# Layer-norm statistics reworked: epsilon added on the Vector engine, reciprocal root taken in place on GpSimd, negated-mean and separate rstd tiles and their GpSimd waits removed

A Trainium2 kernel in raw Bass, reviewed for correctness before it was run.

## The reference

~~~python
import numpy as np
import jax
import jax.numpy as jnp
def _softmax(x, axis=-1):
    return jax.nn.softmax(x, axis=axis)
def _gelu(x):
    return jax.nn.gelu(x, approximate=True)
def _silu(x):
    return jax.nn.silu(x)
def _sigmoid(x):
    return jax.nn.sigmoid(x)
def _layernorm(x, axis=-1, eps=1e-05):
    m = jnp.mean(x, axis=axis, keepdims=True)
    v = jnp.var(x, axis=axis, keepdims=True)
    return (x - m) / jnp.sqrt(v + eps)
def _scatter_add(tgt, idx, src, axis=0):
    return tgt.at[idx].add(src)
def _segment_sum(src, seg, n):
    return jax.ops.segment_sum(src, seg, n)
kernel_name = 'mk_seq_preln_d1_jaxref_r8_76c04f'
def setup_inputs(seed: int=0):
    np.random.seed(seed)
    _w = jnp.asarray
    def _L0_attn_setup():
        import jax, jax.numpy as jnp
        import numpy as np
        D_MODEL = 128
        H = 16
        DH = D_MODEL // H
        WIN = 7
        PAD = WIN // 2
        B, L = (2, 512)
        key = jax.random.key(seed)
        ks = jax.random.split(key, 12)
        s = lambda k, shape: jax.random.normal(k, shape, dtype=jnp.float32) * 0.02
        return {'x': jax.random.normal(ks[0], (B, L, D_MODEL), dtype=jnp.float32), 'wq': s(ks[1], (D_MODEL, D_MODEL)), 'wk': s(ks[2], (D_MODEL, D_MODEL)), 'wv': s(ks[3], (D_MODEL, D_MODEL)), 'wo': s(ks[4], (D_MODEL, D_MODEL)), 'bo': s(ks[5], (D_MODEL,)), 'cw1': s(ks[6], (H, 32, 1)), 'cb1': s(ks[7], (H, 32)), 'cw2': s(ks[8], (H, 32, 32)), 'cb2': s(ks[9], (H, 32)), 'cw3': s(ks[10], (H, 1, 32)), 'cb3': s(ks[11], (H, 1))}
    _L0_attn_in = _L0_attn_setup()
    def _L0_ffn_setup():
        import jax, jax.numpy as jnp
        import numpy as np
        HIDDEN = 128
        FFN = 512
        NUM_EXPERTS = 8
        TOP_K = 2
        BATCH, SEQ = (2, 256)
        key = jax.random.key(seed)
        ks = jax.random.split(key, 6)
        s_h = 1.0 / np.sqrt(HIDDEN)
        s_f = 1.0 / np.sqrt(FFN)
        return {'hidden_states': jax.random.normal(ks[0], (BATCH, SEQ, HIDDEN), jnp.float32), 'gate_w': jax.random.uniform(ks[1], (HIDDEN, NUM_EXPERTS), jnp.float32, -s_h, s_h), 'gate_b': jax.random.uniform(ks[2], (NUM_EXPERTS,), jnp.float32, -s_h, s_h), 'w1': jax.random.uniform(ks[3], (NUM_EXPERTS, HIDDEN, FFN), jnp.float32, -s_h, s_h), 'w3': jax.random.uniform(ks[4], (NUM_EXPERTS, HIDDEN, FFN), jnp.float32, -s_h, s_h), 'w2': jax.random.uniform(ks[5], (NUM_EXPERTS, FFN, HIDDEN), jnp.float32, -s_f, s_f)}
    _L0_ffn_in = _L0_ffn_setup()
    _d = {'L0_attn_x': _L0_attn_in['x'], 'L0_attn_wq': _L0_attn_in['wq'], 'L0_attn_wk': _L0_attn_in['wk'], 'L0_attn_wv': _L0_attn_in['wv'], 'L0_attn_wo': _L0_attn_in['wo'], 'L0_attn_bo': _L0_attn_in['bo'], 'L0_attn_cw1': _L0_attn_in['cw1'], 'L0_attn_cb1': _L0_attn_in['cb1'], 'L0_attn_cw2': _L0_attn_in['cw2'], 'L0_attn_cb2': _L0_attn_in['cb2'], 'L0_attn_cw3': _L0_attn_in['cw3'], 'L0_attn_cb3': _L0_attn_in['cb3'], 'L0_ffn_gate_w': _L0_ffn_in['gate_w'], 'L0_ffn_gate_b': _L0_ffn_in['gate_b'], 'L0_ffn_w1': _L0_ffn_in['w1'], 'L0_ffn_w3': _L0_ffn_in['w3'], 'L0_ffn_w2': _L0_ffn_in['w2']}
    _x0 = _d['L0_attn_x']
    _d['L0_attn_x'] = jax.random.normal(jax.random.fold_in(jax.random.key(seed), 1), (4, 1024, 128), dtype=_x0.dtype)
    del _x0
    return _d
def reference(L0_attn_x, L0_attn_wq, L0_attn_wk, L0_attn_wv, L0_attn_wo, L0_attn_bo, L0_attn_cw1, L0_attn_cb1, L0_attn_cw2, L0_attn_cb2, L0_attn_cw3, L0_attn_cb3, L0_ffn_gate_w, L0_ffn_gate_b, L0_ffn_w1, L0_ffn_w3, L0_ffn_w2):
    def _L0_attn_ref(x, wq, wk, wv, wo, bo, cw1, cb1, cw2, cb2, cw3, cb3):
        import jax, jax.numpy as jnp
        import numpy as np
        D_MODEL = 128
        H = 16
        DH = D_MODEL // H
        WIN = 7
        PAD = WIN // 2
        B, L = (2, 512)
        b, l, d = x.shape
        def heads(w):
            return (x @ w.T).reshape(b, l, H, DH).transpose(0, 2, 1, 3)
        Q, K, V = (heads(wq), heads(wk), heads(wv))
        Kp = jnp.pad(K, ((0, 0), (0, 0), (PAD, PAD), (0, 0)))
        Vp = jnp.pad(V, ((0, 0), (0, 0), (PAD, PAD), (0, 0)))
        idx = jnp.arange(l)[:, None] + jnp.arange(WIN)[None, :]
        Kw = Kp[:, :, idx]
        Vw = Vp[:, :, idx]
        scores = jnp.einsum('bhld,bhlwd->bhlw', Q, Kw) / np.float32(np.sqrt(DH))
        attn = jax.nn.softmax(scores, axis=-1)
        pos = jnp.linspace(0.0, 1.0, WIN, dtype=jnp.float32)[:, None]
        gelu = lambda z: jax.nn.gelu(z, approximate=False)
        h = gelu(jnp.einsum('wi,hji->hwj', pos, cw1) + cb1[:, None, :])
        h = gelu(jnp.einsum('hwi,hji->hwj', h, cw2) + cb2[:, None, :])
        cwt = (jnp.einsum('hwi,hji->hwj', h, cw3) + cb3[:, None, :])[..., 0]
        conn = jax.nn.softmax(cwt, axis=-1)[None, :, None, :]
        fw = attn * conn
        fw = fw / (fw.sum(axis=-1, keepdims=True) + 1e-09)
        out = jnp.einsum('bhlw,bhlwd->bhld', fw, Vw)
        out = out.transpose(0, 2, 1, 3).reshape(b, l, d)
        return out @ wo.T + bo
    def _L0_ffn_ref(hidden_states, gate_w, gate_b, w1, w3, w2):
        import jax, jax.numpy as jnp
        import numpy as np
        HIDDEN = 128
        FFN = 512
        NUM_EXPERTS = 8
        TOP_K = 2
        BATCH, SEQ = (2, 256)
        B, S, D = hidden_states.shape
        T = B * S
        x = hidden_states.reshape(T, D)
        logits = x @ gate_w + gate_b
        probs = jax.nn.softmax(logits.astype(jnp.float32), axis=-1)
        top_w, top_idx = jax.lax.top_k(probs, TOP_K)
        top_w = top_w / jnp.sum(top_w, axis=-1, keepdims=True)
        combine = jnp.zeros((T, NUM_EXPERTS), jnp.float32)
        combine = combine.at[jnp.arange(T)[:, None], top_idx].set(top_w)
        combine = combine.astype(x.dtype)
        h = jax.nn.silu(jnp.einsum('td,edf->tef', x, w1)) * jnp.einsum('td,edf->tef', x, w3)
        out_e = jnp.einsum('tef,efd->ted', h, w2)
        out = jnp.einsum('ted,te->td', out_e, combine)
        return out.reshape(B, S, D)
    x = L0_attn_x
    x = x + _L0_attn_ref(_layernorm(x, axis=-1), L0_attn_wq, L0_attn_wk, L0_attn_wv, L0_attn_wo, L0_attn_bo, L0_attn_cw1, L0_attn_cb1, L0_attn_cw2, L0_attn_cb2, L0_attn_cw3, L0_attn_cb3)
    x = x + _L0_ffn_ref(_layernorm(x, axis=-1), L0_ffn_gate_w, L0_ffn_gate_b, L0_ffn_w1, L0_ffn_w3, L0_ffn_w2)
    return x
_drawn_inputs = setup_inputs
def setup_inputs(seed=0):
    import zlib
    import numpy as np
    out = dict(_drawn_inputs(seed))
    spreads = {}
    factors = {'L0_attn_wq': 8.0,
     'L0_attn_wk': 8.0,
     'L0_attn_wv': 2.694,
     'L0_attn_cw1': 64.0,
     'L0_attn_cb1': 64.0,
     'L0_attn_cw2': 64.0,
     'L0_attn_cb2': 64.0,
     'L0_attn_cw3': 64.0,
     'L0_ffn_gate_b': 3.245,
     'L0_attn_cb3': 8.0}
    for name, (base, spread) in spreads.items():
        noise = np.random.default_rng([zlib.crc32(name.encode()), seed]).standard_normal(out[name].shape)
        drawn = base * np.exp(spread * noise) if base else spread * noise
        out[name] = jnp.asarray(drawn.astype(out[name].dtype))
    for name, factor in factors.items():
        out[name] = (out[name] * factor).astype(out[name].dtype)
    return out
~~~

## The kernel before

This version passed the check below.

Parts that the change does not touch are left out, as marked.

~~~python
import numpy as np
from contextlib import ExitStack
import concourse.bass as bass
from concourse import mybir
P = 128
F32 = mybir.dt.float32
F32R = mybir.dt.float32r
BF16 = mybir.dt.bfloat16
I32 = mybir.dt.int32
U32 = mybir.dt.uint32
ALU = mybir.AluOpType
ACT = mybir.ActivationFunctionType
AX = mybir.AxisListType
H = 16
DH = P // H
WIN = 7
PAD = WIN // 2
WH = WIN * H
EPS = 1e-5
RING = 8
def build(nc, x, wqT, wkT, wvT, woT, bo, conn_in, gate_w, gate_b, w1, w3, w2, ident_in, heads_in, spread_in, iota_in, count_in, reset_in, out):
    B, L, D = x.shape
    T = B * L
    E, _, F = w1.shape
    FC = F // P
    CH = 512
    NT = CH // P
    NC = T // CH
    CPS = L // CH
    TILES = T // P
    CI = 32
# ... lines 32 to 34 left out
    K = 2
    SLOTS = -(-(K * T // P + E - 1) // RING) * RING
    ROW = D + K
    token_rows = nc.dram_tensor("token_rows", (T + P, ROW), F32).ap()
    token_tiles = token_rows.rearrange("(n p) d -> p n d", p=P)
    with ExitStack() as ctx:
        def sb(name, shape, dt=F32):
            return ctx.enter_context(nc.sbuf_tensor(name, shape, dt))
        def bank(name):
            return ctx.enter_context(nc.psum_tensor(name, [P, 512], F32))
        def sem(name):
            return ctx.enter_context(nc.semaphore(name))
        x_tok = sb("x_tok", [P, TILES, D])
        KV = B * (L + 2 * PAD)
        attn_mem = sb("attn_mem", [P, 2 * KV + 3 * CH])
# ... lines 50 to 72 left out
        NCI = conn_in.shape[1]
        w_raw_mem = sb("w_raw_mem", [P, 4 * F])
        w_raw, = share(w_raw_mem, [(P, 4, F)])
        conn_p, count_w = share(w_raw_mem, [(WH, NCI), (P, 2, P)])
        products = sb("products", [P, 3 * CH])
        prod, = share(products, [(P, 3, CH)])
        upto, ahead, passed, empty, from_tile, from_part, second, token = share(
            products, [(P, E, TILES), (P, E, TILES), (1, SLOTS, E)] + [(P, SLOTS)] * 5)
        values = sb("values", [P, 4 * CH])
        pv, = share(values, [(P, 4, CH)])
        y = share(values, [(P, D)] * RING)
        xn_mem = sb("xn_mem", [P, max(2 * NT * D, RING * ROW)])
        xn, = share(xn_mem, [(P, 2, NT, D)])
        xg = share(xn_mem, [(P, ROW)] * RING)
        soft_a, soft_b = (sb(f"soft_{n}", [P, 2 * F]) for n in "ab")
        sil, = share(soft_a, [(P, 2, F)])
        shifted, expd = share(soft_a, [(P, NT, WH)] * 2)
        spread_raw, = share(soft_a, [(WH, WIN, P)])
        hid, = share(soft_b, [(P, 2, F)])
        weighted, fw = share(soft_b, [(P, NT, WH)] * 2)
        place_of_mem, = share(soft_b, [(P, K * E, TILES)])
        place_of = place_of_mem.rearrange("p (k e) t -> p k e t", k=K)
        ident = sb("ident", [P, P])
        heads = sb("heads", [P, (2 * WIN - 1) * H])
        hidT = sb("hidT", [P, 2, F])
        scoresT = hidT[0:WH, 0, :]
        spread = sb("spread", [WH, WIN, P], F32R)
        neg_half = sb("neg_half", [P, NT])
        stats = sb("stats", [P, NT, 6])
        mean_var1 = sb("mean_var1", [P, 2, NT, 2])
        mean_var2 = sb("mean_var2", [P, 2, NT, 2])
        rstd = sb("rstd", [P, 2, NT])
        nmean = sb("nmean", [P, 2, NT])
        xnT = sb("xnT", [P, 2, CH])
        top_score = sb("top_score", [P, NT, H])
        sum_exp = sb("sum_exp", [P, NT, H])
        sum_wgt = sb("sum_wgt", [P, NT, H])
        denom = sb("denom", [P, NT, H])
        inv_den = sb("inv_den", [P, NT, H])
        hi_mem = sb("hi_mem", [P, CH], F32R)
        lo_mem = sb("lo_mem", [P, CH], F32R)
        fwT_hi, fwT_lo = (t[0:WH, :] for t in (hi_mem, lo_mem))
        x_hi, x_lo = (t[:, 0:2 * P].rearrange("p (r n) -> p r n", r=2) for t in (hi_mem, lo_mem))
        x2n = sb("x2n", [P, 2, NT, ROW])
        x2nT = sb("x2nT", [P, CH])
        conn = sb("conn", [P, WH])
        c_h1 = sb("c_h1", [WH, CI])
        c_pre = hidT[:].rearrange("p a f -> p (a f)")[0:WH, 0:CI * CI].rearrange("p (j i) -> p j i", j=CI)
        c_h2 = sb("c_h2", [WH, CI])
        c_out = sb("c_out", [WH, 1])
        c_rep = sb("c_rep", [WH, P])
        c_row = sb("c_row", [P, WH])
        c_max = sb("c_max", [P, H])
        c_sum = sb("c_sum", [P, H])
        logit = sb("logit", [P, NT, E])
        best = sb("best", [P, NT, 8])
        best_at = sb("best_at", [P, NT, 8], U32)
        gap = sb("gap", [P, 2, NT])
        gap_exp = sb("gap_exp", [P, 2, NT])
        one_plus = sb("one_plus", [P, NT])
        IOTA = iota_in.shape[1]
        iota = sb("iota", [P, IOTA])
# ... lines 135 to 146 left out
        slot_tile = sb("slot_tile", [P, K, TILES])
        slot_part = sb("slot_part", [P, K, TILES])
        hots = attn_mem[:].bitcast(BF16)
        PH = K * TILES * P
        part_hot = hots[:, 0:PH].rearrange("p (n c) -> p n c", c=P)
        tile_hot = hots[:, PH:PH + K * TILES * 2 * SLOTS].rearrange("p (n a s) -> p n a s", a=2, s=SLOTS)
        slot_meta = sb("slot_meta", [P, SLOTS, 2], I32)
        expert_f = sb("expert_f", [1, SLOTS])
        expert_of = sb("expert_of", [1, SLOTS], I32)
        zero_rows = sb("zero_rows", [P, ROW])
        meta = [sb(f"meta{r}", [P, 2], I32) for r in range(RING)]
        coef = [sb(f"coef{r}", [P, 1]) for r in range(RING)]
        ps_tr = bank("ps_tr")
        ps_fw = bank("ps_fw")
        ps_proj = [bank(f"ps_proj{i}") for i in range(2)]
        ps_score = bank("ps_score")
        ps_exp = [bank(f"ps_exp{i}") for i in range(2)]
        ps_att = bank("ps_att")
        ps_count = ps_score
        ps_x, ps_hid, ps_y = ps_tr, ps_fw, ps_att
        ps_gate, ps_up = ps_proj, ps_exp
        x_loaded = [sem(f"x_loaded{c}") for c in range(NC)]
        first_loaded = sem("first_loaded")
        conn_loaded = sem("conn_loaded")
        small_loaded = sem("small_loaded")
        ffn_loaded = sem("ffn_loaded")
        pads_zero = sem("pads_zero")
        consts_set = sem("consts_set")
        dve_done = sem("dve_done")
        pool_done = sem("pool_done")
        conn_ready = sem("conn_ready")
        conn_act = sem("conn_act")
        conn_dve = sem("conn_dve")
        conn_rows = sem("conn_rows")
        ln1_stats = sem("ln1_stats")
        xn_ready = sem("xn_ready")
        x_turned = sem("x_turned")
        xnT_ready = sem("xnT_ready")
        projected = sem("projected")
        qkv_ready = sem("qkv_ready")
        qk_ready = sem("qk_ready")
        scored = sem("scored")
        scoresT_ready = sem("scoresT_ready")
        scores_turned = sem("scores_turned")
        scores_shifted = sem("scores_shifted")
        exp_ready = sem("exp_ready")
        weighted_ready = sem("weighted_ready")
        fw_ready = sem("fw_ready")
        fw_turned = sem("fw_turned")
        fwT_hi_ready = sem("fwT_hi_ready")
        fwT_ready = sem("fwT_ready")
        spread_done = sem("spread_done")
        pv_ready = sem("pv_ready")
        pair_ready = sem("pair_ready")
        wo_done = sem("wo_done")
        bias_added = sem("bias_added")
        x2_ready = sem("x2_ready")
        ln2_stats = sem("ln2_stats")
        x2n_ready = sem("x2n_ready")
        x2_turned = sem("x2_turned")
        x2nT_ready = sem("x2nT_ready")
# ... lines 208 to 242 left out
        FIRST = 16 * len(first)
        CONN = 16 * len(conn_first)
        SMALL = 16 * len(small)
        STEPS = range(-6, NC + 2)
# ... lines 247 to 264 left out
        QLEAD = 1
# ... lines 266 to 268 left out
        UNITS = (WIN + 1) // 2
# ... lines 270 to 272 left out
        def _(sp):
            for c in range(NC):
                sp.dma_start(x_tok[:, c * NT:(c + 1) * NT, :], x_rows[:, c * NT:(c + 1) * NT, :]).then_inc(x_loaded[c], 16)
            def load_w(n):
                if n >= 4:
                    sp.wait_ge(w_split, n - 3)
                sp.dma_start(w_raw[:, n % 4, :], (w1, w3)[n % 2][n // 2]).then_inc(w_loaded[n % 4], 16)
            sp.wait_ge(conn_dve, 3)
            sp.wait_ge(consts_set, 1)
            sp.dma_start(w2_sb[:], w2.rearrange("e (j p) d -> p e j d", p=P)).then_inc(ffn_loaded, 16)
            sp.wait_ge(zero_ready, 1)
            sp.dma_start(token_rows[T:T + P, :], zero_rows[:]).then_inc(x2_stored, 16)
            sp.dma_start(out[T:T + P, :], zero_rows[:, 0:D]).then_inc(x2_stored, 16)
            for n in range(6):
                load_w(n)
            for c in range(NC):
                for n in range(6 + 2 * c, min(8 + 2 * c, 2 * E)):
                    load_w(n)
                sp.wait_ge(x2_ready, c + 1)
                sp.dma_start(out_rows[:, c * NT:(c + 1) * NT, :], x_tok[:, c * NT:(c + 1) * NT, :]).then_inc(x2_stored, 16)
                sp.wait_ge(x2n_ready, c + 1)
                sp.wait_ge(weights_ready, c + 1)
                sp.dma_start(token_tiles[:, c * NT:(c + 1) * NT, :], x2n[:, c % 2]).then_inc(rows_stored[c % 2], 16)
        @block.gpsimd
        def _(pool):
            nc.gpsimd.memset(neg_half[:], -0.5)
            nc.gpsimd.memset(zero_rows[:], 0.0).then_inc(zero_ready, 1)
            for t in (keysT, valsT):
                nc.gpsimd.memset(t[:, :, 0:PAD], 0.0)
                last = nc.gpsimd.memset(t[:, :, L + PAD:], 0.0)
            last.then_inc(pads_zero, 1)
            pool.wait_ge(pads_zero, 1)
            chain = [0]
            def link(ins):
                chain[0] += 1
                ins.then_inc(pool_done, 1)
                pool.wait_ge(pool_done, chain[0])
            def normalise(c, which, mv, src, dst, ready):
                r, m = rstd[:, which], nmean[:, which]
                if c:
                    pool.wait_ge(ready, c)
                link(nc.gpsimd.tensor_scalar(r, mv[:, :, 1], EPS, None, ALU.add))
                nc.gpsimd.tensor_scalar(m, mv[:, :, 0], -1.0, None, ALU.mult)
                link(nc.gpsimd.tensor_tensor(r, r, neg_half[:], ALU.pow))
                for t in range(NT):
                    last = nc.gpsimd.tensor_scalar(dst[:, t, :], src[:, t, :], m[:, t:t + 1], r[:, t:t + 1],
                                                   ALU.add, ALU.mult)
                last.then_inc(ready, 1)
            def weigh(c):
                if c == 0:
                    pool.wait_ge(conn_ready, 1)
                pool.wait_ge(exp_ready, c + 1)
                if c >= 1:
                    pool.wait_ge(fw_ready, c)
                nc.gpsimd.tensor_tensor(weighted, expd, conn[:].rearrange("p (a n) -> p a n", a=1).to_broadcast([P, NT, WH]),
                                        ALU.mult).then_inc(weighted_ready, 1)
            def ln1(c):
                pool.wait_ge(ln1_stats, c + 1)
                if c >= 2:
                    pool.wait_ge(x_turned, c - 1)
                normalise(c, 0, mean_var1[:, c % 2], x_tok[:, c * NT:(c + 1) * NT, :], xn[:, c % 2], xn_ready)
            def add_bias(c):
                if c == 0:
                    pool.wait_ge(small_loaded, SMALL)
                pool.wait_ge(xn_ready, c + 1)
                nc.gpsimd.tensor_tensor(x_tok[:, c * NT:(c + 1) * NT, :], x_tok[:, c * NT:(c + 1) * NT, :],
                                        bo_sb[:].rearrange("p (a n) -> p a n", a=1).to_broadcast([P, NT, D]), ALU.add).then_inc(bias_added, 1)
            def ln2(c):
                pool.wait_ge(ln2_stats, c + 1)
                if c >= 2:
                    pool.wait_ge(x2_turned, c - 1)
                    pool.wait_ge(rows_stored[c % 2], 16 * (c // 2))
                normalise(c, 1, mean_var2[:, c % 2], x_tok[:, c * NT:(c + 1) * NT, :], x2n[:, c % 2, :, 0:D], x2n_ready)
            def split_w(c, m):
                n = 2 * c + m
                pool.wait_ge(w_hi_ready, n + 1)
                nc.gpsimd.tensor_tensor(w_lo[:, m, c, :], w_raw[:, n % 4, :], w_hi[:, m, c, :].bitcast(F32),
                                        ALU.subtract).then_inc(w_split, 1)
            def add_pair(c, u):
                pool.wait_ge(pv_ready, WIN * c + 2 * u + 2)
                a = 2 * u % 4
                nc.gpsimd.tensor_tensor(pv[:, a, :], pv[:, a, :], pv[:, a + 1, :], ALU.add).then_inc(pair_ready, 1)
            for i in STEPS:
                on(weigh, i + 1)
                on(add_pair, i, 0)
                on(add_bias, i + 1)
                on(split_w, i + 1, 0)
                on(add_pair, i, 1)
                on(ln2, i - 1)
                on(add_pair, i, 2)
                on(ln1, i + 6)
                on(split_w, i + 1, 1)
            pool.wait_ge(table_read, 1)
            for b in range(2):
                pool.wait_ge(rows_stored[b], 16 * (NC // 2))
            pool.wait_ge(x2_stored, 16 * (NC + 2))
            def count(n):
                return n if isinstance(n, int) else pool.to_reg(n)
            def gather(s, i, r):
                pool.wait_ge(xg_turned, s - (RING - 1)) if not isinstance(s, int) or s >= RING else None
                pool.wait_ge(coef_ready, s - (RING - 1)) if not isinstance(s, int) or s >= RING else None
                pool.wait_ge(scattered[r], 16 * i) if not isinstance(s, int) or s >= RING else None
                copied = count(s + 1)
                nc.gpsimd.tensor_copy(meta[r][:], slot_meta[:, bass.ds(s, 1), :].rearrange("p a b -> p (a b)")).then_inc(meta_copied, 1)
                pool.wait_ge(table_read, 1)
                pool.wait_ge(meta_copied, copied)
                nc.gpsimd.indirect_dma_start(out=xg[r], out_offset=None, in_=token_rows[:, :],
                                             in_offset=bass.IndirectOffsetOnAxis(ap=meta[r][:, 0:1].bitcast(U32), axis=0)).then_inc(gathered[r], 16)
            def scatter(s, i, r):
# ... lines 382 to 387 left out
                elif not isinstance(i, int) or i:
                    pool.wait_ge(scattered[RING - 1], earlier)
                nc.gpsimd.indirect_dma_start(out=out[:, :], out_offset=bass.IndirectOffsetOnAxis(ap=meta[r][:, 0:1].bitcast(U32), axis=0),
                                             in_=y[r], in_offset=None, compute_op=ALU.add).then_inc(scattered[r], 16)
            tile_steps(pool, -5, SLOTS - 1, [(5, gather), (0, scatter)])
            for r in range(RING):
                pool.wait_ge(scattered[r], 16 * (SLOTS // RING))
        @block.scalar
        def _(act):
            for dst, src in first:
                act.dma_start(dst, src).then_inc(first_loaded, 16)
            for dst, src in conn_first:
                act.dma_start(dst, src).then_inc(conn_loaded, 16)
            for dst, src in small:
                act.dma_start(dst, src).then_inc(small_loaded, 16)
            def connect_1():
                act.wait_ge(conn_dve, 1)
# ... lines 405 to 416 left out
            def qkv_out(c):
                b, o = cols(c)
                if c >= 3:
                    act.wait_ge(qk_ready, WIN * (c - 2))
                dst = [queriesT[:, c % 3, :], keysT[:, b, PAD + o:PAD + o + CH], valsT[:, b, PAD + o:PAD + o + CH]]
                for j in range(3):
                    act.wait_ge(projected, 3 * c + j + 1)
                    nc.scalar.copy(dst[j], ps_proj[(3 * c + j) % 2][:]).then_inc(qkv_ready, 1)
            def scoresT_out(c):
                act.wait_ge(scored, WIN * (c + 1))
# ... lines 427 to 486 left out
        def _(dve):
            chain = [0]
            def link(ins):
                chain[0] += 1
                ins.then_inc(dve_done, 1)
                dve.wait_ge(dve_done, chain[0])
            by_head = "p (w h) -> p h w"
            ends = np.cumsum([CI, CI, CI * CI, CI, CI, 1, 1])
            cw1, cb1, cw2, cb2, cw3, cb3, pos = (conn_p[:, a:b] for a, b in zip([0, *ends], ends))
            def connect_1():
                dve.wait_ge(conn_loaded, CONN)
                nc.vector.scalar_tensor_tensor(out=c_h1[:], in0=cw1, scalar=pos, in1=cb1, op0=ALU.mult, op1=ALU.add).then_inc(conn_dve, 1)
            def connect_2():
                dve.wait_ge(conn_act, 1)
                link(nc.vector.tensor_tensor(c_pre, cw2.rearrange("p (j i) -> p j i", i=CI),
                                             c_h1[:].rearrange("p (a i) -> p a i", a=1).to_broadcast([WH, CI, CI]), ALU.mult))
                link(nc.vector.tensor_reduce(c_h2[:], c_pre, AX.X, ALU.add))
                nc.vector.tensor_tensor(c_h2[:], c_h2[:], cb2, ALU.add).then_inc(conn_dve, 1)
            def connect_3():
                dve.wait_ge(conn_act, 2)
                link(nc.vector.tensor_tensor(c_h2[:], c_h2[:], cw3, ALU.mult))
                link(nc.vector.tensor_reduce(c_out[:], c_h2[:], AX.X, ALU.add))
                link(nc.vector.tensor_tensor(c_out[:], c_out[:], cb3, ALU.add))
                nc.vector.tensor_copy(c_rep[:], c_out[:].to_broadcast([WH, P])).then_inc(conn_dve, 1)
            def consts():
                dve.wait_ge(small_loaded, SMALL)
                nc.vector.tensor_copy(spread[:], spread_raw[:])
                nc.vector.tensor_copy(iota16[:], iota[:, 0:P])
                nc.vector.tensor_copy(count_w16[:], count_w).then_inc(consts_set, 1)
            def connect_4():
                dve.wait_ge(conn_rows, 1)
                link(nc.vector.tensor_reduce(c_max[:], ps_att[:, 0:WH].rearrange(by_head, h=H), AX.X, ALU.max))
                nc.vector.tensor_tensor(c_row[:].rearrange("p (w h) -> p w h", h=H), ps_att[:, 0:WH].rearrange("p (w h) -> p w h", h=H),
                                        c_max[:].rearrange("p (a h) -> p a h", a=1).to_broadcast([P, WIN, H]), ALU.subtract).then_inc(conn_dve, 1)
            def connect_5():
                dve.wait_ge(conn_act, 3)
                link(nc.vector.tensor_reduce(c_sum[:], c_row[:].rearrange(by_head, h=H), AX.X, ALU.add))
                link(nc.vector.reciprocal(c_sum[:], c_sum[:]))
                nc.vector.tensor_tensor(conn[:].rearrange("p (w h) -> p w h", h=H), c_row[:].rearrange("p (w h) -> p w h", h=H),
                                        c_sum[:].rearrange("p (a h) -> p a h", a=1).to_broadcast([P, WIN, H]), ALU.mult).then_inc(conn_ready, 1)
            def moments(src, mv, ready):
                for t in range(NT):
                    last = nc.vector.bn_stats(stats[:, t, :], src[:, t, :])
                link(last)
                for t in range(NT):
                    last = nc.vector.bn_aggr(mv[:, t, :], stats[:, t, :])
                link(last)
                nc.vector.engine_nop().then_inc(ready, 1)
            def ln1(c):
                dve.wait_ge(x_loaded[c], 16)
                if c >= 2:
                    dve.wait_ge(xn_ready, c - 1)
                moments(x_tok[:, c * NT:(c + 1) * NT, :], mean_var1[:, c % 2], ln1_stats)
            def qk(c, w):
                b, o = cols(c)
                if w == 0:
                    dve.wait_ge(pads_zero, 1)
                    dve.wait_ge(qkv_ready, 3 * (c + 2 if c % CPS < CPS - 1 else c + 1))
                n = WIN * c + w
                if n >= 3:
                    dve.wait_ge(scored, n - 2)
                nc.vector.tensor_tensor(prod[:, n % 3, :], queriesT[:, c % 3, :],
                                        keysT[:, b, o + w:o + w + CH], ALU.mult).then_inc(qk_ready, 1)
            s_whn = ps_tr[:, 0:NT * WH]
            def per_head(t):
                return t.rearrange("p t (a h) -> p t a h", a=1).to_broadcast([P, NT, WIN, H])
            def softmax_a(c):
                dve.wait_ge(scores_turned, c + 1)
                link(nc.vector.tensor_reduce(top_score[:], s_whn.rearrange("p (t w h) -> p t h w", t=NT, w=WIN), AX.X, ALU.max))
                if c >= 1:
                    dve.wait_ge(exp_ready, c)
                nc.vector.tensor_tensor(shifted.rearrange("p t (w h) -> p t w h", h=H),
                                        s_whn.rearrange("p (t w h) -> p t w h", t=NT, w=WIN),
                                        per_head(top_score[:]), ALU.subtract).then_inc(scores_shifted, 1)
            def softmax_b(c):
                dve.wait_ge(exp_ready, c + 1)
                nc.vector.tensor_reduce(sum_exp[:], expd.rearrange("p t (w h) -> p t h w", h=H), AX.X, ALU.add)
                dve.wait_ge(weighted_ready, c + 1)
                link(nc.vector.tensor_reduce(sum_wgt[:], weighted.rearrange("p t (w h) -> p t h w", h=H), AX.X, ALU.add))
                link(nc.vector.scalar_tensor_tensor(out=denom[:], in0=sum_exp[:], scalar=1e-9, in1=sum_wgt[:],
                                                    op0=ALU.mult, op1=ALU.add))
                link(nc.vector.reciprocal(inv_den[:], denom[:]))
                if c >= 1:
                    dve.wait_ge(fw_turned, c)
                nc.vector.tensor_tensor(fw.rearrange("p t (w h) -> p t w h", h=H),
                                        weighted.rearrange("p t (w h) -> p t w h", h=H),
                                        per_head(inv_den[:]), ALU.mult).then_inc(fw_ready, 1)
            def fwT_rest(c):
                dve.wait_ge(fwT_hi_ready, c + 1)
                nc.vector.tensor_tensor(fwT_lo, ps_fw[0:WH, :], fwT_hi.bitcast(F32), ALU.subtract).then_inc(fwT_ready, 1)
            def gate(c):
                ts = slice(c * NT, (c + 1) * NT)
# ... lines 579 to 587 left out
                if c >= 2:
                    dve.wait_ge(gap_exp_ready, c - 1)
                nc.vector.tensor_tensor(gap[:, c % 2, :], best[:, :, 1], best[:, :, 0], ALU.subtract).then_inc(gap_ready, 1)
                link(last)
                for k in range(K):
# ... lines 593 to 595 left out
                nc.vector.tensor_tensor(either[:, :, ts], chosen[:, 0, :, ts], chosen[:, 1, :, ts], ALU.add)
            def weights(c):
                dve.wait_ge(gap_exp_ready, c + 1)
                if c >= 2:
                    dve.wait_ge(rows_stored[c % 2], 16 * (c // 2))
                link(nc.vector.tensor_scalar(one_plus[:], gap_exp[:, c % 2, :], 1.0, None, ALU.add))
                link(nc.vector.reciprocal(x2n[:, c % 2, :, D], one_plus[:]))
                nc.vector.tensor_tensor(x2n[:, c % 2, :, D + 1], gap_exp[:, c % 2, :], x2n[:, c % 2, :, D], ALU.mult).then_inc(weights_ready, 1)
            def pvs(c, w):
                b, o = cols(c)
                n = WIN * c + w
                dve.wait_ge(spread_done, n + 1)
                if w >= 4:
                    dve.wait_ge(wo_done, UNITS * c + (w - 4) // 2 + 1)
                elif c:
                    last_there = max(v for v in range(WIN) if v % 4 == w)
                    dve.wait_ge(wo_done, UNITS * (c - 1) + last_there // 2 + 1)
                nc.vector.tensor_tensor(pv[:, w % 4, :], ps_exp[n % 2][:], valsT[:, b, o + w:o + w + CH],
                                        ALU.mult).then_inc(pv_ready, 1)
            def residual(c):
                dve.wait_ge(wo_done, UNITS * (c + 1))
                dve.wait_ge(bias_added, c + 1)
                xs = x_tok[:, c * NT:(c + 1) * NT, :]
                nc.vector.tensor_tensor(xs, ps_att[:].rearrange("p (t d) -> p t d", t=NT), xs, ALU.add).then_inc(x2_ready, 1)
            def ln2(c):
                xs = x_tok[:, c * NT:(c + 1) * NT, :]
                dve.wait_ge(x2_ready, c + 1)
                if c >= 2:
                    dve.wait_ge(x2n_ready, c - 1)
                moments(xs, mean_var2[:, c % 2], ln2_stats)
            for i in STEPS:
                for w in range(WIN):
                    on(pvs, i, w)
                    on(qk, i + 2 + (w + QLEAD) // WIN, (w + QLEAD) % WIN)
                    if w == 0:
                        on(residual, i - 1)
                    if w == 1:
                        on(softmax_a, i + 1)
                    if w == 2:
                        on(ln2, i - 1)
                    if w == 3:
                        on(softmax_b, i + 1)
                    if w == 4:
                        on(gate, i - 2)
                    if w == 5:
                        on(ln1, i + 6)
                    if w == 6:
                        on(weights, i - 2)
                on(fwT_rest, i + 1)
                if i == -5:
                    connect_1()
                if i == -4:
                    connect_2()
                    consts()
                if i == -3:
                    connect_3()
                if i == -2:
                    connect_4()
                    connect_5()
            dve.wait_ge(counted, 1)
            flat = "p e t -> p (e t)"
            before, count = (ps_count[:, j * E * TILES:(j + 1) * E * TILES].rearrange("p (e t) -> p e t", e=E) for j in range(2))
            link(nc.vector.tensor_tensor_scan(upto.rearrange(flat), reset[:].rearrange(flat), count.rearrange(flat), 0.0, ALU.mult, ALU.add))
            nc.vector.tensor_tensor(ahead, upto, count, ALU.subtract)
            link(nc.vector.tensor_scalar(need_i[:], upto[:, :, TILES - 1], float(P - 1), None, ALU.add))
            link(nc.vector.tensor_scalar(need_i[:], need_i[:], P.bit_length() - 1, None, ALU.arith_shift_right))
            link(nc.vector.tensor_copy(need[:], need_i[:]))
            link(nc.vector.tensor_tensor_scan(need_upto[:], reset[:, 1, 1:1 + E], need[:], 0.0, ALU.mult, ALU.add))
            nc.vector.tensor_tensor(begin[:], need_upto[:], need[:], ALU.subtract)
            link(nc.vector.tensor_tensor(ahead, ahead, before, ALU.add))
            link(nc.vector.scalar_tensor_tensor(out=ahead, in0=begin[:].rearrange("p (e a) -> p e a", a=1).to_broadcast([P, E, TILES]), scalar=float(P),
                                                in1=ahead, op0=ALU.mult, op1=ALU.add))
            for k in range(K):
                last = nc.vector.tensor_tensor(place_of[:, k], chosen[:, k], ahead, ALU.mult)
            link(last)
            link(nc.vector.tensor_reduce(slot[:], place_of[:].rearrange("p k e t -> p k t e"), AX.X, ALU.add))
            link(nc.vector.tensor_copy(slot_i[:, 0], slot[:]))
            nc.vector.tensor_scalar(slot_i[:, 1], slot_i[:, 0], P.bit_length() - 1, None, ALU.arith_shift_right)
            link(nc.vector.tensor_scalar(slot_i[:, 2], slot_i[:, 0], P - 1, None, ALU.bitwise_and))
            nc.vector.tensor_copy(slot_tile[:], slot_i[:, 1])
            link(nc.vector.tensor_copy(slot_part[:], slot_i[:, 2]))
            G = 8
            for g in range(0, K * TILES, G):
                for n in range(g, g + G):
                    k, t = divmod(n, TILES)
                    nc.vector.tensor_scalar(part_hot[:, n, :], iota16[:], slot_part[:, k, t:t + 1], None, ALU.is_equal)
                    last = nc.vector.tensor_scalar(tile_hot[:, n, 0, :], iota16[:, 0:SLOTS], slot_tile[:, k, t:t + 1], float(n + 1),
                                                   ALU.is_equal, ALU.mult)
                link(last)
                nc.vector.tensor_scalar(tile_hot[:, g:g + G, 1, :], tile_hot[:, g:g + G, 0, :], 1.0, own, ALU.min, ALU.mult).then_inc(hots_ready, 1)
            link(nc.vector.tensor_tensor(passed, need_upto[0:1].rearrange("p (a e) -> p a e", a=1).to_broadcast([1, SLOTS, E]),
                                         iota[0:1, 0:SLOTS].rearrange("p (s a) -> p s a", a=1).to_broadcast([1, SLOTS, E]), ALU.is_le))
            link(nc.vector.tensor_reduce(expert_f[:], passed, AX.X, ALU.add))
            link(nc.vector.tensor_scalar(expert_of[:], expert_f[:], float(E - 1), None, ALU.min))
            dve.wait_ge(table_done, 1)
            tab_tile, tab_part = ps_count[:, 0:SLOTS], ps_count[:, SLOTS:2 * SLOTS]
            link(nc.vector.tensor_scalar(empty, tab_tile, 0.0, None, ALU.is_equal))
            nc.vector.scalar_tensor_tensor(out=from_tile, in0=empty, scalar=float(K * TILES + 1), in1=tab_tile, op0=ALU.mult, op1=ALU.add)
            link(nc.vector.scalar_tensor_tensor(out=from_part, in0=empty, scalar=own, in1=tab_part, op0=ALU.mult, op1=ALU.add))
            link(nc.vector.tensor_scalar(second, from_tile, float(TILES + 1), None, ALU.is_ge))
            link(nc.vector.scalar_tensor_tensor(out=token, in0=second, scalar=-float(TILES), in1=from_tile, op0=ALU.mult, op1=ALU.add))
            link(nc.vector.tensor_scalar(token, token, -1.0, float(P), ALU.add, ALU.mult))
            nc.vector.tensor_scalar(slot_meta[:, :, 1].bitcast(F32), second, -2.0, 2.0, ALU.mult, ALU.add)
            link(nc.vector.tensor_tensor(slot_meta[:, :, 0], token, from_part, ALU.add))
            nc.vector.engine_nop().then_inc(table_read, 1)
            def split_x(s, i, r):
                dve.wait_ge(xg_turned, s + 1)
                if not isinstance(s, int) or s >= 2:
                    dve.wait_ge(up_done, s - 1)
                link_x(nc.vector.tensor_copy(x_hi[:, r % 2, :], ps_x[:, 0:P]), s)
                nc.vector.tensor_tensor(x_lo[:, r % 2, :], ps_x[:, 0:P], x_hi[:, r % 2, :].bitcast(F32), ALU.subtract).then_inc(xg_split, 1)
            def link_x(ins, s):
                ins.then_inc(x_hi_ready, 1)
                dve.wait_ge(x_hi_ready, s + 1)
            def weigh(s, i, r):
# ... lines 711 to 715 left out
            def hidden(s, i, r):
                dve.wait_ge(silu_done, s + 1)
                dve.wait_ge(up_done, s + 1)
                if not isinstance(s, int) or s >= 2:
                    dve.wait_ge(hid_turned, s - 1)
                nc.vector.tensor_tensor(hid[:, r % 2, :], sil[:, r % 2, :], ps_up[r % 2][:], ALU.mult).then_inc(hid_ready, 1)
            tile_steps(dve, -2, SLOTS - 1, [(2, split_x), (2, weigh), (1, hidden)])
        @block.tensor
        def _(pe):
# ... lines 725 to 728 left out
            def turn(c):
                pe.wait_ge(xn_ready, c + 1)
                if c:
                    pe.wait_ge(xnT_ready, c)
                if c >= 5:
                    pe.wait_ge(scores_shifted, c - 4)
                for t in range(NT):
                    last = nc.tensor.transpose(ps_tr[:, t * P:(t + 1) * P], xn[:, c % 2, t, :], ident[:])
                last.then_inc(x_turned, 1)
            def project(c):
# ... lines 739 to 757 left out
            def turn2(c):
                pe.wait_ge(x2n_ready, c + 1)
                pe.wait_ge(fwT_ready, min(c + 3, NC))
                if c:
                    pe.wait_ge(logits_read, c)
                for t in range(NT):
                    last = nc.tensor.transpose(ps_fw[:, t * P:(t + 1) * P], x2n[:, c % 2, t, 0:D], ident[:])
                last.then_inc(x2_turned, 1)
            def turn_fw(c):
# ... lines 767 to 825 left out
            G = 8
# ... lines 827 to 842 left out
            def up(s, i, r):
                e = expert(s)
                pe.wait_ge(xg_split, s + 1)
                if not isinstance(s, int) or s >= 2:
                    pe.wait_ge(hid_ready, s - 1)
                for m, (dst, done) in enumerate(((ps_gate, gate_done), (ps_up, up_done))):
                    hi, lo = (w[:, m, bass.ds(e, 1), :].rearrange("p a f -> p (a f)") for w in (w_hi, w_lo))
                    nc.tensor.matmul(dst[r % 2][:], x_hi[:, r % 2, :], hi, start=True, stop=False)
                    nc.tensor.matmul(dst[r % 2][:], x_hi[:, r % 2, :], lo, start=False, stop=False)
                    nc.tensor.matmul(dst[r % 2][:], x_lo[:, r % 2, :], hi, start=False, stop=True).then_inc(done, 1)
            def turn_hid(s, i, r):
                pe.wait_ge(hid_ready, s + 1)
# ... lines 855 to 869 left out
def kernel(**inputs):
# ... lines 871 to 877 left out
    def per_place(v):
        v = v.reshape(H, -1)
        return np.broadcast_to(v[None], (WIN,) + v.shape).reshape(WH, -1)
    pos = np.repeat(np.linspace(0.0, 1.0, WIN, dtype=np.float32), H)[:, None]
    ident = np.eye(P, dtype=np.float32)
    heads = np.repeat(np.eye(H, dtype=np.float32), DH, axis=0)
# ... lines 884 to 891 left out
    arrays = {
# ... lines 893 to 895 left out
        "ident": ident, "heads": wide_heads, "spread": spread.reshape(WH, WIN, P),
        "iota": np.concatenate([np.broadcast_to(np.arange(P, dtype=np.float32), (P, P)), np.arange(P, dtype=np.float32)[:, None]], axis=1),
        "count": np.stack([np.triu(np.ones((P, P), np.float32), 1), np.ones((P, P), np.float32)], axis=1),
        "reset": reset,
# ... lines 900 to 902 left out
    args = [nc.dram_tensor(f"in_{k}", v.shape, mybir.dt.from_np(v.dtype), kind="ExternalInput").ap() for k, v in arrays.items()]
    out = nc.dram_tensor("out_y", (tokens + P, P), F32, kind="ExternalOutput").ap()
# ... lines 905 to 908 left out
~~~

## The change

The change shortens the GpSimd share of both layer norms. The Vector engine now adds epsilon to the variance as the last step of `moments`, replacing the `engine_nop` that only raised the semaphore. GpSimd raises that column to the power -0.5 in place, and `tensor_scalar` normalises with a subtract and a multiply taken straight from the mean/rstd pair. This removes two GpSimd instructions per normalise, the tiles `rstd` and `nmean`, and several waits. The double-buffered statistics tiles now carry the ordering.

~~~diff
--- before.py
+++ after.py
@@ -98,12 +98,10 @@
         scoresT = hidT[0:WH, 0, :]
         spread = sb("spread", [WH, WIN, P], F32R)
         neg_half = sb("neg_half", [P, NT])
         stats = sb("stats", [P, NT, 6])
-        mean_var1 = sb("mean_var1", [P, 2, NT, 2])
-        mean_var2 = sb("mean_var2", [P, 2, NT, 2])
-        rstd = sb("rstd", [P, 2, NT])
-        nmean = sb("nmean", [P, 2, NT])
+        mean_rstd1 = sb("mean_rstd1", [P, 2, NT, 2])
+        mean_rstd2 = sb("mean_rstd2", [P, 2, NT, 2])
         xnT = sb("xnT", [P, 2, CH])
         top_score = sb("top_score", [P, NT, H])
         sum_exp = sb("sum_exp", [P, NT, H])
         sum_wgt = sb("sum_wgt", [P, NT, H])
@@ -172,9 +170,9 @@
         ffn_loaded = sem("ffn_loaded")
         pads_zero = sem("pads_zero")
         consts_set = sem("consts_set")
         dve_done = sem("dve_done")
-        pool_done = sem("pool_done")
+        rstd_ready = sem("rstd_ready")
         conn_ready = sem("conn_ready")
         conn_act = sem("conn_act")
         conn_dve = sem("conn_dve")
         conn_rows = sem("conn_rows")
@@ -300,24 +298,16 @@
             for t in (keysT, valsT):
                 nc.gpsimd.memset(t[:, :, 0:PAD], 0.0)
                 last = nc.gpsimd.memset(t[:, :, L + PAD:], 0.0)
             last.then_inc(pads_zero, 1)
-            pool.wait_ge(pads_zero, 1)
-            chain = [0]
-            def link(ins):
-                chain[0] += 1
-                ins.then_inc(pool_done, 1)
-                pool.wait_ge(pool_done, chain[0])
-            def normalise(c, which, mv, src, dst, ready):
-                r, m = rstd[:, which], nmean[:, which]
-                if c:
-                    pool.wait_ge(ready, c)
-                link(nc.gpsimd.tensor_scalar(r, mv[:, :, 1], EPS, None, ALU.add))
-                nc.gpsimd.tensor_scalar(m, mv[:, :, 0], -1.0, None, ALU.mult)
-                link(nc.gpsimd.tensor_tensor(r, r, neg_half[:], ALU.pow))
-                for t in range(NT):
-                    last = nc.gpsimd.tensor_scalar(dst[:, t, :], src[:, t, :], m[:, t:t + 1], r[:, t:t + 1],
-                                                   ALU.add, ALU.mult)
+            norms = [0]
+            def normalise(mv, src, dst, ready):
+                nc.gpsimd.tensor_tensor(mv[:, :, 1], mv[:, :, 1], neg_half[:], ALU.pow).then_inc(rstd_ready, 1)
+                norms[0] += 1
+                pool.wait_ge(rstd_ready, norms[0])
+                for t in range(NT):
+                    last = nc.gpsimd.tensor_scalar(dst[:, t, :], src[:, t, :], mv[:, t, 0:1], mv[:, t, 1:2],
+                                                   ALU.subtract, ALU.mult)
                 last.then_inc(ready, 1)
             def weigh(c):
                 if c == 0:
                     pool.wait_ge(conn_ready, 1)
@@ -329,9 +319,9 @@
             def ln1(c):
                 pool.wait_ge(ln1_stats, c + 1)
                 if c >= 2:
                     pool.wait_ge(x_turned, c - 1)
-                normalise(c, 0, mean_var1[:, c % 2], x_tok[:, c * NT:(c + 1) * NT, :], xn[:, c % 2], xn_ready)
+                normalise(mean_rstd1[:, c % 2], x_tok[:, c * NT:(c + 1) * NT, :], xn[:, c % 2], xn_ready)
             def add_bias(c):
                 if c == 0:
                     pool.wait_ge(small_loaded, SMALL)
                 pool.wait_ge(xn_ready, c + 1)
@@ -341,9 +331,9 @@
                 pool.wait_ge(ln2_stats, c + 1)
                 if c >= 2:
                     pool.wait_ge(x2_turned, c - 1)
                     pool.wait_ge(rows_stored[c % 2], 16 * (c // 2))
-                normalise(c, 1, mean_var2[:, c % 2], x_tok[:, c * NT:(c + 1) * NT, :], x2n[:, c % 2, :, 0:D], x2n_ready)
+                normalise(mean_rstd2[:, c % 2], x_tok[:, c * NT:(c + 1) * NT, :], x2n[:, c % 2, :, 0:D], x2n_ready)
             def split_w(c, m):
                 n = 2 * c + m
                 pool.wait_ge(w_hi_ready, n + 1)
                 nc.gpsimd.tensor_tensor(w_lo[:, m, c, :], w_raw[:, n % 4, :], w_hi[:, m, c, :].bitcast(F32),
@@ -530,14 +520,14 @@
                 link(last)
                 for t in range(NT):
                     last = nc.vector.bn_aggr(mv[:, t, :], stats[:, t, :])
                 link(last)
-                nc.vector.engine_nop().then_inc(ready, 1)
+                nc.vector.tensor_scalar(mv[:, :, 1], mv[:, :, 1], EPS, None, ALU.add).then_inc(ready, 1)
             def ln1(c):
                 dve.wait_ge(x_loaded[c], 16)
                 if c >= 2:
                     dve.wait_ge(xn_ready, c - 1)
-                moments(x_tok[:, c * NT:(c + 1) * NT, :], mean_var1[:, c % 2], ln1_stats)
+                moments(x_tok[:, c * NT:(c + 1) * NT, :], mean_rstd1[:, c % 2], ln1_stats)
             def qk(c, w):
                 b, o = cols(c)
                 if w == 0:
                     dve.wait_ge(pads_zero, 1)
@@ -621,9 +611,9 @@
                 xs = x_tok[:, c * NT:(c + 1) * NT, :]
                 dve.wait_ge(x2_ready, c + 1)
                 if c >= 2:
                     dve.wait_ge(x2n_ready, c - 1)
-                moments(xs, mean_var2[:, c % 2], ln2_stats)
+                moments(xs, mean_rstd2[:, c % 2], ln2_stats)
             for i in STEPS:
                 for w in range(WIN):
                     on(pvs, i, w)
                     on(qk, i + 2 + (w + QLEAD) // WIN, (w + QLEAD) % WIN)
~~~

## The check

The check is the build for the chip, then a run in the instruction-level simulator with its race detector on. The run must end, and the outputs must be finite and agree with the reference within bounds. The ways it can end:

A. it passes
B. a data race: two accesses to the same memory (SBUF, PSUM or DRAM) that nothing orders, a PSUM bank conflict among them
C. a semaphore race: a wait that different increments can meet, or an increment or clear that is not ordered with a wait and can change what the wait sees
D. deadlock or hang: instructions wait on each other for ever, whether the build finds the cycle, the simulator stops, or the run times out
E. NaN or inf turns up in an output or on the way
F. wrong values: finite, but they differ from the reference by more than the check allows
G. a read of memory that was never written or still holds another tile's data, or an access out of bounds
H. the build refuses the kernel: no space, an operand or instruction that the hardware rules do not allow, or a check of the builder such as low-precision accumulation
I. the chip stops the program with an error

## The review, before the run

The GpSimd prologue and the first normalise carry the most risk, because waits were removed there.

**`neg_half` (least trusted).** GpSimd writes it with `nc.gpsimd.memset(neg_half[:], -0.5)`, the first of six memsets. Only the second (`zero_ready`) and the sixth (`pads_zero`) raise a semaphore. The old code then ran `pool.wait_ge(pads_zero, 1)`, which put every later GpSimd instruction after all six. The change deletes that line.

At i = -6 the only call in range is `on(ln1, i + 6)`, so `ln1(0)` comes next. It waits for `ln1_stats >= 1`, then issues `tensor_tensor(mv[:, :, 1], mv[:, :, 1], neg_half[:], ALU.pow)`.

That wait does not order the memset indirectly. `ln1_stats` is raised by Vector's `moments`, which for c = 0 waits only on `x_loaded[0]`, an SP load with no wait before it, and on Vector's own `dve_done` chain. Vector first waits on `pads_zero` in `qk(0, 0)`, at i = -3, w = 6. `zero_ready` is awaited only by SP. `pool.wait_ge(rstd_ready, norms[0])` comes after the pow has read the tile.

The read after write on `neg_half` therefore rests on GpSimd program order alone. The Trainium skill's GPSIMD Engine Reference says completion gates whatever waits on an instruction's semaphore and does not hold back the next Pool instruction. On silicon each core reads only the partitions it wrote itself, so a stale value is unlikely. The simulated value should also be right.

A detector that takes order only from semaphores still sees an unordered write and read. The rest of the kernel's GpSimd and Vector code is written for such a detector. `add_bias` waits for `xn_ready, c + 1` against a read GpSimd itself made five steps earlier. The old `if c: pool.wait_ge(ready, c)` guarded `rstd` the same way. Most Vector chains go through `link`.

**`mean_rstd1`/`mean_rstd2`, within a trip.** `bn_aggr` writes and `link(last)` waits. The epsilon add then runs in place and raises `ready` on its own completion, and GpSimd waits for c + 1. The mean column was finished before that add, so it is ordered too. The pow is followed by the `rstd_ready` wait before `mv[:, t, 1:2]` is read. Safe.

**The same tiles, reused.** Vector rewrites half c % 2 only after `xn_ready >= c - 1` (or `x2n_ready`), which means normalise(c-2) has finished. The removed `pool.wait_ge(ready, c)` protected single-buffered `rstd` and `nmean`, which no longer exist. Safe.

**`stats`.** The wait after `bn_aggr` remains before the next `bn_stats`. Safe.

**`rstd_ready`.** GpSimd raises it once per normalise and waits for the matching count. NC = 4096/512 = 8, so it ends at 16 over both norms. There is one producer and the trips are unrolled. Safe.

**`xn` and `x2n`.** The `x_turned`, `x2_turned` and `rows_stored` waits are unchanged, and they also order GpSimd's own earlier writes through PE and SP. Safe.

**Pads and `zero_rows`.** Vector still waits for `pads_zero` and SP for `zero_ready`. Safe.

**Deadlock.** No cross-engine wait is added. The self-wait follows its own increment.

**Shapes and dtypes.** `mv[:, :, 1]` is [P, NT] with step 2 and matches `neg_half`. The scalars are [P, 1] fp32. Pow with two tensors was already used on GpSimd. The tile footprint falls.

**Numerics.** (x - mean) * (var + eps)^-0.5 is the same formula, with negate-and-add replaced by subtract. EPS is added once.

**Removed names.** No visible line still uses `rstd`, `nmean`, `mean_var1`, `mean_var2` or `pool_done`.

The remaining doubt is whether the detector counts GpSimd program order as ordering.

Chances: A 23, B 70, C 1, D 1, E 1, F 1, G 1, H 2, I 0.

Forecast: B.

## The result

The version failed with a data race.

~~~text
RaceCondition: Single-core race (core 0)
READ(neg_half) without proper synchronization with prior op WRITE(neg_half) which is Pool instruction #5, but this READ is only synchronized with Pool instructions through #4.
Prior Instruction I-136 :  PL Memset out=[dt.float32@neg_half_set:[[4, 128], [1, 4]]] mode=Const constant=3204448256 
Current Instruction I-143 :  PL TensorTensor wait:S[ln1_stats]>=1 out=[dt.float32@mean_rstd1_set+1:[[16, 128], [2, 4]]] in=[dt.float32@mean_rstd1_set+1:[[16, 128], [2, 4]], dt.float32@neg_half_set:[[4, 128], [1, 4]]] op=AluOpType.pow  update:S[rstd_ready]++1
~~~

## The repair

A later version passed the same check. Against the failing version:

~~~diff
--- before.py
+++ after.py
@@ -293,18 +293,19 @@
                 sp.dma_start(token_tiles[:, c * NT:(c + 1) * NT, :], x2n[:, c % 2]).then_inc(rows_stored[c % 2], 16)
         @block.gpsimd
         def _(pool):
             nc.gpsimd.memset(neg_half[:], -0.5)
             nc.gpsimd.memset(zero_rows[:], 0.0).then_inc(zero_ready, 1)
             for t in (keysT, valsT):
                 nc.gpsimd.memset(t[:, :, 0:PAD], 0.0)
                 last = nc.gpsimd.memset(t[:, :, L + PAD:], 0.0)
             last.then_inc(pads_zero, 1)
+            pool.wait_ge(pads_zero, 1)
             norms = [0]
             def normalise(mv, src, dst, ready):
                 nc.gpsimd.tensor_tensor(mv[:, :, 1], mv[:, :, 1], neg_half[:], ALU.pow).then_inc(rstd_ready, 1)
                 norms[0] += 1
                 pool.wait_ge(rstd_ready, norms[0])
                 for t in range(NT):
                     last = nc.gpsimd.tensor_scalar(dst[:, t, :], src[:, t, :], mv[:, t, 0:1], mv[:, t, 1:2],
                                                    ALU.subtract, ALU.mult)
                 last.then_inc(ready, 1)
~~~

## Why

The fault is an unordered write and read of `neg_half`, both on GpSimd. The write is `nc.gpsimd.memset(neg_half[:], -0.5)`, the first memset in the visible GpSimd block. The tool prints it as I-136 with constant 3204448256, which is 0xBF000000, the fp32 pattern of -0.5. The read is the third operand of `nc.gpsimd.tensor_tensor(mv[:, :, 1], mv[:, :, 1], neg_half[:], ALU.pow)`, printed as I-143.

The message itself gives the trip. The wait `S[ln1_stats]>=1` is `c + 1` with c = 0. The output `mean_rstd1_set+1` with step 2 is column 1 of half 0. So this is the pow of `ln1(0)`, the first normalise.

Six memsets stand before that pow. The first raises no semaphore, the second raises `zero_ready` and the sixth raises `pads_zero`. Before the pow, GpSimd now waits only on `ln1_stats`. Vector raises it from `moments`, having waited for `x_loaded[0]` and for its own `dve_done` chain, and none of these depends on a GpSimd memset. So no wait carries GpSimd's write to GpSimd's read. The message states this as numbers: the write is Pool instruction #5 and the read is synchronised only through #4. What instructions #1 to #4 are is not shown.

The change removed two things that stood between the write and the read:

- `pool.wait_ge(pads_zero, 1)`, which waited for the last memset.
- The old link on the EPS add, which waited on `pool_done` before the old pow. That add was issued after the memsets on the same engine, so its completion may have covered them too. Whether it alone would have satisfied the check is not run.

The repair puts back `pool.wait_ge(pads_zero, 1)` after the sixth memset and changes nothing else. The wait is for the completion of an instruction issued after the `neg_half` memset on the same engine, and the passing run shows that the detector accepts this as covering the earlier memset. It is a real semaphore wait placed before the read, so it cures the missing order and does not merely hide it.

The following stayed in the passing version, so the check does not fault them in themselves:

- the epsilon add on Vector
- the in-place pow
- the `ALU.subtract` form
- the merged `mean_rstd1` and `mean_rstd2` tiles
- the dropped `if c: pool.wait_ge(ready, c)`
- the `rstd_ready` counting

The evidence does not settle whether later reads of `neg_half` would also have been reported, since one report is shown. Nor does it settle whether a semaphore raised by the `neg_half` memset itself would do in place of `pads_zero` (not run).

## On a chip

Wrong numbers on a chip are unlikely but not excluded by anything shown. The Trainium skill's GPSIMD Engine Reference assigns each core its own 16 partitions and warns of stale reads where a Pool instruction reads partitions that a different core wrote in the preceding one; here each core reads what it wrote itself, with five memsets and the `ln1_stats` wait in between. No chip run is shown. That page has a core start an instruction as soon as it finishes its share of the one before, but does not say that the earlier write has landed in SBUF by then.

## The review in hindsight

The forecast was right, and it named the tile, both instructions and the trip. The deciding step was to trace what raises the one wait left before the pow: "That wait does not order the memset indirectly." It followed `ln1_stats` to `x_loaded[0]` and placed Vector's first `pads_zero` wait later, in `qk(0, 0)`. It also saw that the `rstd_ready` wait comes after the read.

The doubt it kept, whether GpSimd program order counts as ordering, is answered by the message: it does not.

One gap is real. The review laid the lost order on the deleted `pads_zero` wait alone. The old code also had `link(nc.gpsimd.tensor_scalar(r, mv[:, :, 1], EPS, None, ALU.add))` ahead of the pow, and that wait on `pool_done` stood between the memsets and the read as well. Moving the epsilon add to Vector removed it, so the change took away two waits; whether the second alone would have satisfied the check was not run. This did not alter the forecast.

## What to carry to other kernels

When a wait is deleted, list every earlier write that it ordered, including constants set once in the prologue, and find another wait for each one before its first reader. A wait named after one buffer may be the only thing that orders a neighbouring buffer: here `pads_zero` also covered `neg_half`. In this run the race detector did not accept program order on GpSimd as ordering between a write and a later read of the same tile. Moving an instruction to another engine may also remove the wait that followed it, so check what else that wait covered.
